# A change to a kernel

A Trainium2 kernel in raw Bass. Each change is traced through the code before it is run; then its result is given, and at the end why.

## The inputs

The reference program's inputs, by name, type and shape:

~~~text
L0_attn_x: float32 [4, 2048, 256]
L0_attn_Wq_down: float32 [256, 1024]
L0_attn_Wk_down: float32 [256, 1024]
L0_attn_Wv_down: float32 [256, 1024]
L0_attn_Wq_up_c: float32 [64, 8]
L0_attn_Wq_up_e: float32 [64, 8]
L0_attn_Wk_up_c: float32 [64, 8]
L0_attn_Wk_up_e: float32 [64, 8]
L0_attn_Wv_up: float32 [64, 16]
L0_attn_Wc: float32 [256, 256]
L0_ffn_W_fc: float32 [1024, 256]
L0_ffn_ln_w: float32 [1024]
L0_ffn_ln_b: float32 [1024]
L0_ffn_W_proj: float32 [256, 1024]
~~~

## The kernel

This version passes the check below. Parts that the changes do not touch are left out, as marked.

~~~python
import concourse.bass as bass
from concourse import mybir
from contextlib import ExitStack
fp32 = mybir.dt.float32
fp16 = mybir.dt.float16
bf16 = mybir.dt.bfloat16
ALU = mybir.AluOpType
ACT = mybir.ActivationFunctionType
AX = mybir.AxisListType
P = 128
B, T, C = 4, 2048, 256
H, L, DH = 16, 64, 16
HID = 1024
CC = C // P
HC = HID // P
CH = 512
NCH = B * T // CH
SUB = CH // P
TC = T // CH
G = 4
NQ = B * H // G
QB = H // G
PARTS = 2
ROW = 64
SHIFT = 64.0
LN_EPS = 1e-5
W_EPS = 1e-6
STRIP = 32
def grant(eng, *credits):
    for sem, value in credits:
        eng.nop().then_inc(sem, value)
class Steps:
    def __init__(self, eng, sem, per):
        self.eng, self.sem, self.per, self.n, self.base = eng, sem, per, 0, 0
    def start(self, turn):
        self.base, self.n = turn * self.per, 0
    def done(self, instruction):
        self.n += 1
        instruction.then_inc(self.sem, 1)
    def wait(self):
        self.eng.wait_ge(self.sem, self.base + self.n)
# ... lines 42 to 48 left out
    eng.wait_ge(sem, count)
def make_weights(nc, io, w):
    with ExitStack() as ctx:
        def sb(name, shape, dt=fp32):
            return ctx.enter_context(nc.sbuf_tensor(name, shape, dt))
        def sem(name):
            return ctx.enter_context(nc.semaphore(name))
        down = [sb(f"w_down{m}", [P, CC, H * L]) for m in range(3)]
        downT = sb("w_downT", [P, H // 2, C])
        up = [sb(f"w_up{m}", [P, 16]) for m in range(3)]
        upd = [sb(f"w_upd{m}", [P, 2, DH]) for m in range(3)]
        fc = sb("w_fc_raw", [P, HC, C])
        pj = sb("w_proj_raw", [P, CC, HID])
        fneg = sb("w_fneg", [P, HC, C], fp16)
        fter = sb("w_fter", [P, HC, C], fp16)
        pneg = sb("w_pneg", [P, CC, HID], fp16)
# ... lines 65 to 72 stand in the diff
        thr = sb("w_thr", [P, 2])
        nthr = sb("w_nthr", [P, 2])
        ones = sb("w_ones", [P, P])
        pmax = sb("w_pmax", [P, 3])
        prec = sb("w_prec", [P, 3])
        qkrec = sb("w_qkrec", [P, 1])
        wqk = sb("w_qk_raw", [P, CC, 4 * P])
        wv = sb("w_v_raw", [P, CC, C])
# ... lines 81 to 92 stand in the diff
        s_upd = sem("w_upd_ready")
        s_asum = sem("w_asum_ready")
        s_sum = sem("w_sum_ready")
        s_ter = sem("w_ternary_ready")
        s_tp = sem("w_transposed")
        s_tpr = sem("w_transposed_read")
        s_fo = sem("w_folded")
        s_for = sem("w_folded_read")
        s_th = sem("w_ternary_transposed")
        s_thr = sem("w_ternary_transposed_read")
        s_cs = sem("w_column_sums")
        s_wmax = sem("w_wmax_rows")
        s_wall = sem("w_wmax_all")
        s_pmax = sem("w_projection_max_rows")
        s_pall = sem("w_projection_max_all")
        s_qkrec = sem("w_qk_reciprocal")
        s_qscale = sem("w_qk_scale")
        block = ctx.enter_context(nc.Block())
# ... lines 111 to 134 stand in the diff
            pool.memset(idh[:, :], 0.0).then_inc(s_pool, 1)
            pool.wait_ge(s_pool, 2)
            for m in (w["ident"], idh):
                pool.affine_select(out=m[:, :], in_=m[:, :], compare_op=ALU.not_equal, fill=1.0, base=0,
                                   pattern=[[-1, P]], channel_multiplier=1).then_inc(s_const, 1)
            pool.memset(ones[:, :], 1.0).then_inc(s_const, 1)
            pool.memset(w["mhalf"][:, :], -0.5).then_inc(s_const, 1)
            pool.memset(w["strip"][:, :, :, :], 0.0).then_inc(s_pool, 1)
# ... lines 143 to 155 stand in the diff
            for m in range(3):
                me.done(dve.memset(upd[m][:, :, :], 0.0))
            dve.wait_ge(s_const, 2)
            me.done(dve.tensor_reduce(out=w["mean_cols"][:, :], in_=w["ident"][:, :].rearrange("p (a k) -> p k a", k=2), axis=AX.X,
# ... lines 160 to 170 stand in the diff
                for half in range(2):
                    r = slice(64 * half, 64 * half + 64)
                    if m == 2:
                        dve.tensor_copy(upd[m][r, half, :], up[m][r, :]).then_inc(s_upd, 1)
                        continue
# ... lines 176 to 181 stand in the diff
            me.done(dve.tensor_scalar(nthr[:, :], thr[:, :], -1.0, None, ALU.mult))
            me.wait()
            for n, (raw, neg, ter) in enumerate(((fc, fneg, fter), (pj, pneg, pter))):
                flat = [t[:, :, :].rearrange("p a b -> p (a b)") for t in (raw, neg, ter)]
                me.done(dve.tensor_scalar(flat[1], flat[0], nthr[:, n:n + 1], None, ALU.is_lt))
# ... lines 187 to 193 stand in the diff
            me.done(dve.tensor_scalar(w["wmax"][:, :], w["wall"][:, :], 1e-30, None, ALU.max))
# ... lines 195 to 235 stand in the diff
                for k in range(4):
                    act.wait_ge(s_tp, 4 * m + k + 1)
                    if m and k == 0:
                        act.wait_ge(s_fo, 2 * m)
                    act.activation(downT[:, 2 * k:2 * k + 2, :],
                                   tp[k % 2][:, :].rearrange("p (a c) -> p a c", a=2), ACT.Copy).then_inc(s_tpr, 1)
                for cc in range(CC):
                    act.wait_ge(s_fo, 2 * m + cc + 1)
                    if m == 2:
                        act.activation(wv[:, cc, :], fo[cc][:, 0:C], ACT.Copy).then_inc(s_for, 1)
                        continue
                    scale = float(DH) ** -0.5 if m == 0 else 1.0
                    base = m * 2 * P
                    src = fo[cc][:, 0:H * DH].rearrange("p (h e) -> p h e", e=DH)
                    act.activation(wqk[:, cc, base:base + P].rearrange("p (h e) -> p h e", e=8),
                                   src[:, :, 0:8], ACT.Copy, scale=scale)
                    for g in range(2):
                        i = act.activation(
# ... lines 254 to 267 stand in the diff
                        for cc in range(CC):
                            i = pe.transpose(tp[k % 2][:, a * C + cc * P:a * C + (cc + 1) * P],
                                             down[m][:, cc, (2 * k + a) * P:(2 * k + a + 1) * P], w["ident"][:, :])
                    i.then_inc(s_tp, 1)
                pe.wait_ge(s_tpr, 4 * m + 4)
                if m == 0:
                    pe.wait_ge(s_upd, 10)
                n = 2 * DH
                for cc in range(CC):
                    if m:
                        pe.wait_ge(s_for, 2 * (m - 1) + cc + 1)
                    for hp in range(H // 2):
                        i = pe.matmul(fo[cc][:, hp * n:(hp + 1) * n], lhsT=downT[:, hp, cc * P:(cc + 1) * P],
# ... lines 281 to 309 stand in the diff
        def sb(name, shape, dt=fp32):
            return ctx.enter_context(nc.sbuf_tensor(name, shape, dt))
        def sem(name):
            return ctx.enter_context(nc.semaphore(name))
        X, x_loaded = w["X"], w["x_loaded"]
        xn = sb("xn", [P, SUB, C])
        xh = sb("xh", [P, CC, CH], fp16)
        xl = sb("xl", [P, CC, CH], fp16)
        st6 = sb("st6", [P, SUB, 6])
        mv = sb("mv", [P, SUB, 2])
        ve = sb("ve", [P, SUB])
        rstd = sb("rstd", [P, SUB])
        nmr = sb("nmr", [P, SUB])
        part = [sb(f"part{i}", [P, PARTS, CH], fp16) for i in range(4)]
        rope = sb("rope", [P, CH])
        rot = sb("rot", [P, CH])
# ... lines 326 to 331 left out
        fmm = sb("fmm", [P, SUB])
# ... lines 333 to 337 left out
        bank = [ctx.enter_context(nc.psum_tensor(f"bank{i}", [P, CH], fp32)) for i in range(8)]
        stats_ready = sem("stats_ready")
        rstd_ready = sem("rstd_ready")
        fvar_ready = sem("fvar_ready")
        frs_ready = sem("frs_ready")
        xn_ready = sem("xn_ready")
# ... lines 344 to 363 left out
        ffn_read = sem("ffn_read")
# ... lines 365 to 370 left out
        x_v = io["x"].rearrange("(n s p) c -> n p s c", p=P, s=SUB)
# ... lines 372 to 376 left out
        def _(sp):
            grant(sp, (R_ready, 1), (R_stored, 16), (v_stored, 16), (part_stored, 16))
            def body(ch, par):
                sp.wait_ge(xn_ready, ch + 1)
                sp.wait_ge(xc_ready, ch + 1)
                if not isinstance(ch, int):
                    sp.dma_start(X[par][:, None, :, :], x_v[bass.ds(ch + 2, 1), :, :, :].rearrange("n p s c -> p n s c"))\
                        .then_inc(x_loaded[par], 16)
                b, t = ch // TC, ch % TC
                def store_part(m, tile):
# ... lines 387 to 391 left out
                    for a in range(PARTS):
                        for p0, n, e0, ne in rows:
                            dst = qk_v[m][a, bass.ds(b, 1), :, e0:e0 + ne, bass.ds(t * CH, CH)]
                            sp.dma_start(dst, part[2 * m + tile][p0:p0 + n, a, :]).then_inc(part_stored, 16)
# ... lines 396 to 403 left out
                sp.dma_start(R_v[bass.ds(ch, 1), :, :, :].rearrange("n p s c -> p n s c"), R[:, None, :, :])\
                    .then_inc(R_stored, 16)
            with sp.Fori(0, NCH // 2 - 1) as i2:
                for par in range(2):
                    body(i2 * 2 + par, par)
            load_qk(sp, scr, 0, w["Q0"], w["K0"], w["qk_loaded0"])
            for par in range(2):
                body(NCH - 2 + par, par)
            for k in range(2):
                sp.wait_ge(x_loaded[k], 16 * (NCH // 2))
            sp.wait_ge(part_stored, 16 + 16 * STORES * NCH)
        @block.gpsimd
        def _(pool):
            def rsqrt(out, in_):
                return pool.tensor_tensor(out=out[:, :], in0=in_[:, :], in1=w["mhalf"][:, :], op=ALU.pow)
            def add_constant(par, loaded):
                pool.wait_ge(x_loaded[par], loaded)
# ... lines 421 to 432 stand in the diff
                    add_constant(1 - par, i2 * 16 + 16 + 16 * par)
                pool.wait_ge(fvar_ready, ch + 1)
                rsqrt(frs, fve).then_inc(frs_ready, 1)
            with pool.Fori(0, NCH // 2 - 1) as i2:
                for par in range(2):
                    body(i2, par, False)
            for par in range(2):
                body(NCH // 2 - 1, par, par == 1)
        @block.vector
        def _(dve):
            me = Steps(dve, steps, 13)
            spare = dve.alloc_register("spare_of_dve")
            def stats(x, loaded, count):
                dve.wait_ge(loaded, count)
                for s in range(SUB):
                    i = dve.bn_stats(st6[:, s, :], x[:, s, :])
                me.done(i)
                wait_apart(dve, spare, steps, me.base + me.n, x_loaded[0], 16)
                for s in range(SUB):
                    i = dve.bn_aggr(mv[:, s, :], st6[:, s, :])
                me.done(i)
                me.wait()
                dve.tensor_scalar(ve[:, :], mv[:, :, 1], LN_EPS, None, ALU.add).then_inc(stats_ready, 1)
            def normalise(x, count):
                dve.wait_ge(rstd_ready, count)
                me.done(dve.scalar_tensor_tensor(out=nmr[:, :], in0=mv[:, :, 0], scalar=-1.0, in1=rstd[:, :],
                                                 op0=ALU.mult, op1=ALU.mult))
                me.wait()
                for s in range(SUB):
                    i = dve.tensor_scalar(xn[:, s, :], x[:, s, :], rstd[:, s:s + 1], nmr[:, s:s + 1],
                                          ALU.mult, ALU.add)
                i.then_inc(xn_ready, 1)
            def low_x(turn):
                for cc in range(CC):
                    dve.wait_ge(xT_ready, turn * CC + cc + 1)
                    dve.tensor_tensor(out=xl[:, cc, :], in0=bank[4 + cc][:, :], in1=xh[:, cc, :], op=ALU.subtract)\
                        .then_inc(xl_ready, 1)
            def low_g(ch, hc):
                dve.wait_ge(gh_ready, ch * HC + hc + 1)
                dve.scalar_tensor_tensor(out=gl[:, hc, :], in0=g[:, hc, 0, :], scalar=w["lnw"][:, hc:hc + 1],
                                         in1=gh[:, hc, :], op0=ALU.mult, op1=ALU.subtract).then_inc(gl_ready, 1)
            def read_plain(m, ch):
                dve.wait_ge(part_stored, ch * (16 * STORES) + 16)
                dve.wait_ge(high_ready, ch * 2 + m + 1)
                dve.scalar_tensor_tensor(out=part[2 * m][:, 1, :], in0=bank[2 * m][:, :], scalar=w["qscale"][:, 0:1],
                                         in1=part[2 * m][:, 0, :], op0=ALU.mult, op1=ALU.subtract).then_inc(qk_read, 1)
            def read_rotated(m, ch, t):
                src = bank[2 * m + 1]
                dve.wait_ge(qk_ready, ch * 4 + 2 * m + 2)
                dve.scalar_tensor_tensor(out=rope[:, :], in0=src[:, :], scalar=w["qscale"][:, 0:1], in1=w["cos"][:, t],
                                         op0=ALU.mult, op1=ALU.mult)
                for p0 in (0, 64):
                    i = dve.scalar_tensor_tensor(out=rot[64 - p0:128 - p0, :], in0=src[p0:p0 + 64, :],
                                                 scalar=w["qscale"][p0:p0 + 64, 0:1], in1=w["sin"][p0:p0 + 64, t],
                                                 op0=ALU.mult, op1=ALU.mult)
                i.then_inc(qk_read, 1)
            def split_rotated(m, ch):
                dst = part[2 * m + 1]
                dve.wait_ge(qk_read, ch * 4 + 2 * m + 2)
                me.done(dve.tensor_tensor(out=rope[:, :], in0=rope[:, :], in1=rot[:, :], op=ALU.add))
                me.wait()
                me.done(dve.tensor_copy(dst[:, 0, :], rope[:, :]))
                me.wait()
# ... lines 496 to 509 stand in the diff
                if not last:
                    stats(X[1 - par], x_loaded[1 - par], i2 * 16 + 16 + 16 * par)
                for hc in range(2, 5):
# ... lines 513 to 519 stand in the diff
                low_g(ch, 7)
                read_rotated(0, ch, t)
                read_plain(1, ch)
                split_rotated(0, ch)
                dve.wait_ge(part_ready, ch * 2 + 1)
                read_rotated(1, ch, t)
                if not last:
                    low_x(ch + 1)
                split_rotated(1, ch)
                for s in range(SUB):
                    dve.wait_ge(ffn_ready, ch * 4 + s + 1)
                    me.done(dve.tensor_copy(fst[:, s, :], bank[s][:, C:C + 2]))
                    me.wait()
                    dve.scalar_tensor_tensor(out=ft[:, s, :], in0=w["NB"][:, :], scalar=fst[:, s, 0:1],
                                             in1=bank[s][:, 0:C], op0=ALU.mult, op1=ALU.add).then_inc(ffn_read, 1)
                me.done(dve.tensor_tensor(out=fmm[:, :], in0=fst[:, :, 0], in1=fst[:, :, 0], op=ALU.mult))
                me.wait()
                dve.scalar_tensor_tensor(out=fve[:, :], in0=fst[:, :, 1], scalar=LN_EPS, in1=fmm[:, :],
                                         op0=ALU.add, op1=ALU.subtract).then_inc(fvar_ready, 1)
                dve.wait_ge(frs_ready, ch + 1)
                me.done(dve.tensor_scalar(frw[:, :], frs[:, :], w["wmax"][:, 0:1], None, ALU.mult))
                me.wait()
                dve.wait_ge(ffn_read, ch * 4 + 8)
# ... lines 543 to 556 left out
        def _(act):
            def xT_evac(turn):
                for cc in range(CC):
                    act.wait_ge(xT_in_psum, turn * 2 + cc + 1)
                    act.activation(xh[:, cc, :], bank[4 + cc][:, :], ACT.Copy).then_inc(xT_ready, 1)
            def high(m, ch):
                act.wait_ge(part_stored, ch * (16 * STORES) + 16)
                act.wait_ge(qk_ready, ch * 4 + 2 * m + 1)
                act.activation(part[2 * m][:, 0, :], bank[2 * m][:, :], ACT.Copy, scale=w["qscale"][:, 0:1]).then_inc(high_ready, 1)
            def strips_evac(ch):
                act.wait_ge(strips_summed, ch + 1)
                act.activation(strips[:, :], strip_bank[:, :], ACT.Copy).then_inc(strips_ready, 1)
            xT_evac(0)
            def body(ch, last):
                for hc in range(HC + 1):
                    if hc < HC:
                        act.wait_ge(h_ready, ch * HC + hc + 1)
                        act.activation(g[:, hc, 0, :], hidden_bank[hc % 2][:, :], ACT.Gelu).then_inc(h_read, 1)
                    if hc:
                        act.wait_ge(h_read, ch * HC + hc + 2)
                        act.activation(gh[:, hc - 1, :], g[:, hc - 1, 0, :], ACT.Copy, scale=w["lnw"][:, hc - 1:hc])\
                            .then_inc(gh_ready, 1)
                        act.activation(g[:, hc - 1, 1, :], g[:, hc - 1, 0, :], ACT.Square).then_inc(g2_ready, 1)
# ... lines 580 to 583 left out
                for k in range(2):
                    act.wait_ge(v_ready, ch * 2 + k + 1)
                    act.activation(Vs[:, 2 * k:2 * k + 2, :], hidden_bank[k][:, :].rearrange("p (s c) -> p s c", s=2),
                                   ACT.Copy, scale=w["pall"][:, 2:3]).then_inc(v_read, 1)
# ... lines 588 to 594 left out
        def _(pe):
            def transposes(turn):
                pe.wait_ge(xn_ready, turn + 1)
# ... lines 598 to 607 left out
            def sum_strips(ch):
                pe.wait_ge(g2_ready, ch * HC + HC)
# ... lines 610 to 615 left out
            def query_keys(ch, t, cc):
                if cc == 0:
                    pe.wait_ge(ffn_read, ch * 4 + t + 1)
# ... lines 619 to 629 left out
            def body(ch, last):
                pe.wait_ge(xl_ready, ch * CC + CC)
                for hc in range(HC):
                    if hc >= HC // 2:
                        query_keys(ch, (hc - HC // 2) // 2, hc % 2)
                    pe.wait_ge(h_read, ch * HC + hc + 1)
# ... lines 636 to 642 left out
                pe.wait_ge(h_read, (ch + 1) * HC + 2)
# ... lines 644 to 652 left out
                pe.wait_ge(gl_ready, ch * HC + HC)
# ... lines 654 to 666 left out
ST, SM, PT = 2, 3, 8
SLOTS = 3
# ... lines 669 to 770 left out
def load_qk(sp, scr, quad, q, k, loaded):
    b, hq = quad // QB, quad % QB
    for name, dst, rows in (("Q", q, QROWS), ("K", k, KROWS)):
        for r, a in enumerate(rows):
            src = scr[name].rearrange("a b (q p g e) t -> a b q g e p t", p=G // 2, g=2, e=DH)[a]
# ... lines 776 to 781 left out
def attention(nc, io, w, scr):
    with ExitStack() as ctx:
        def sb(name, shape, dt=fp32):
            return ctx.enter_context(nc.sbuf_tensor(name, shape, dt))
        def sem(name):
            return ctx.enter_context(nc.semaphore(name))
        Q = [w["Q0"]] + [sb(f"Q{i}", [P, G // 2, T], fp16) for i in range(1, SLOTS)]
        K = [w["K0"]] + [sb(f"K{i}", [P, G // 2, T], fp16) for i in range(1, SLOTS)]
        Vr = sb("V_raw", [P, T // P, G * DH])
        V = [sb(f"V{i}", [P, T // P, G, 2 * DH]) for i in range(VSLOTS)]
# ... lines 792 to 794 left out
        ones = sb("ones_b", [P, CH], fp16)
# ... lines 796 to 815 left out
        sm = [ctx.enter_context(nc.psum_tensor(f"sm{i}", [P, CH], fp32)) for i in range(SM)]
        pv = ctx.enter_context(nc.psum_tensor("pv", [P, CH], fp32))
# ... lines 818 to 878 left out
        def _(sp):
            def load_v(quad):
                src = scr["V"].rearrange("n (j p) d -> n p j d", p=P)
                src = src[quad] if isinstance(quad, int) else \
# ... lines 883 to 890 left out
            def load_kc(quad):
                b, hq = quad // QB, quad % QB
                sp.wait_ge(differed, quad) if quad else sp.wait_ge(kc_made, 1)
                for r, a in enumerate(KROWS):
                    src = scr["K"].rearrange("a b (q p g e) t -> a b q g e p t", p=G // 2, g=2, e=DH)[1 - a]
                    for g in range(2):
                        sp.dma_start(KC[ROW * g + r * DH:ROW * g + (r + 1) * DH, :, :], src[b, hq, g, :, :, 0:2 * CH]).then_inc(kc_loaded, 16)
            def load_m(quad, slot, n, last=False):
# ... lines 899 to 902 left out
                for r, src in enumerate((mh[n], ml[n])):
                    for g in range(2):
                        for hp in range(G // 2):
                            first = (g * (G // 2) + hp) * rows
                            sp.dma_start(Q[slot][ROW * g + KD + r:ROW * g + KD + r + 1, hp, cs[0] * CH:(cs[-1] + 1) * CH],
                                         src[first:first + rows, :]).then_inc(m_loaded, 16)
            def move(quad, half):
# ... lines 910 to 914 left out
                for h in range(G):
                    row, first = 2 * DH * h, G * DH * (quad % 2) + DH * h
# ... lines 917 to 925 left out
            def spread_inverse(quad, half):
# ... lines 927 to 930 left out
                for h in range(G):
                    first = G * DH * (quad % 2) + DH * h
                    sp.dma_start(spread[half][first:first + DH, :], scr["I"][k, h:h + 1, :].to_broadcast([DH, WIDE])).then_inc(inverse_spread, 16)
            def move_third():
# ... lines 935 to 940 left out
                for h in range(G):
                    row, first = 2 * DH * h, G * DH * (quad % 2) + DH * h
                    sp.dma_start(Yc[quad // QB % 2][first:first + DH, quad % QB // 2, t], Y[row:row + DH, t]).then_inc(y_moved, 16)
            def invert_third():
# ... lines 945 to 950 left out
                for h in range(G):
                    first = G * DH * (quad % 2) + DH * h
# ... lines 953 to 1019 left out
        def _(pool):
# ... lines 1021 to 1023 left out
            pool.affine_select(out=mask[:, CH - P:], in_=mask[:, CH - P:], compare_op=ALU.is_ge, fill=-1e30, base=0,
                               pattern=[[-1, P]], channel_multiplier=1).then_inc(consts, 1)
# ... lines 1026 to 1031 left out
            def difference_of_keys(quad, slot, loaded):
                base = 5 * quad
# ... lines 1034 to 1050 left out
            def normalise(quad, half):
                pool.wait_ge(inverse_spread, 16 * G * (2 * quad + half + 1))
                y = Yc[quad // QB % 2][:, quad % QB // 2, WIDE * half:WIDE * (half + 1)]
                pool.tensor_tensor(out=y, in0=y, in1=spread[half][:, :], op=ALU.mult).then_inc(normed, 1)
# ... lines 1055 to 1064 left out
            def body(quad, slot, last):
                d = 0
                for n, (c, j, width) in enumerate(order):
# ... lines 1068 to 1075 left out
                    if n == SUB * 3 and not last:
                        turn, nxt = quad // SLOTS, (slot + 1) % SLOTS
# ... lines 1078 to 1082 left out
                    for u in (2 * n, 2 * n + 1):
                        x = prob[(slot * UNITS + u) % PT][:, :, 0:P]
                        wait_apart(pool, spare, exp_done, unit_done(quad, NUMBERS[last][u]), pool_steps, 1)
                        pool.affine_select(out=x, in_=x, compare_op=ALU.is_ge, fill=0.0, base=0,
                                           pattern=[[0, 2], [1, P]], channel_multiplier=-1).then_inc(masked, 1)
# ... lines 1088 to 1096 left out
        def _(act):
# ... lines 1098 to 1103 left out
            def evac(quad, c):
# ... lines 1105 to 1108 left out
                act.activation(Y[:, c * CH:(c + 1) * CH], pv[:, :], ACT.Copy).then_inc(pv_read, 1)
# ... lines 1110 to 1135 left out
            act.activation(ynT[:, :], sm[((NQ - 1) % SLOTS * NE + e) % SM][:, :], ACT.Copy).then_inc(sm_read, 1)
        @block.vector
        def _(dve):
            spare = dve.alloc_register("spare_of_dve_a")
            def reduce_rows(n):
# ... lines 1141 to 1143 left out
                dve.tensor_reduce(out=out, in_=pm[:, :, t, 0:cs[-1] + 1], axis=AX.X, op=ALU.max).then_inc(m_ready, 1)
            def split_rows(quad, slot, e, n, nth):
# ... lines 1146 to 1150 left out
                dve.tensor_scalar(mh[n][:, :], x, -1.0 / SHIFT, None, ALU.mult).then_inc(mrow_hi, 1)
# ... lines 1152 to 1154 left out
            def invert(k):
                dve.wait_ge(sums_loaded, 16 * k + 16)
                dve.reciprocal(inverse[:, :], sums[:, :]).then_inc(inverted, 1)
            def add(quad, slot, e, g, s):
# ... lines 1159 to 1164 left out
                dve.tensor_tensor(out=residual(g)[:, s, :], in0=residual(g)[:, s, :], in1=x[:, 0:C], op=ALU.add).then_inc(sm_read, 1)
            def take(quad, slot, e, last):
# ... lines 1167 to 1192 left out
                else:
                    dve.wait_ge(sm_ready, quad * NE + e + 1)
                    dve.tensor_reduce(out=pm[:, row, t, k:k + 1], in_=x, axis=AX.X, op=ALU.max).then_inc(sm_read, 1)
# ... lines 1196 to 1199 left out
            dve.tensor_reduce(out=low_rows[:, :], in_=cols, axis=AX.XY, op=ALU.add).then_inc(apart_made, 1)
            dve.wait_ge(apart_made, 1)
            dve.tensor_scalar(low_rows[:, :], low_rows[:, :], -1.0, None, ALU.mult).then_inc(low_rows_made, 1)
# ... lines 1203 to 1228 left out
            dve.reciprocal(rec[:, :, :], turned[:, :, :, DH]).then_inc(rec_ready, 1)
# ... lines 1230 to 1237 left out
            for k in range(2):
# ... lines 1239 to 1241 left out
                dve.tensor_tensor(out=residual(g)[:, t, :], in0=residual(g)[:, t, :], in1=x[:, :].rearrange("p (s c) -> p s c", s=SUB // 2),
                                  op=ALU.add).then_inc(sm_read, 1)
        @block.tensor
        def _(pe):
# ... lines 1246 to 1256 left out
            def fill(quad, slot, e):
# ... lines 1258 to 1309 left out
            pe.matmul(pv[:, 0:1], lhsT=w["ident"][:, :], rhs=w["ident"][:, 0:1], start=True, stop=True).then_inc(exp_done, ST)
            pe.matmul(pv[:, 0:1], lhsT=w["ident"][:, :], rhs=w["ident"][:, 0:1], start=True, stop=True).then_inc(pair_used, PT // 2)
# ... lines 1312 to 1320 left out
            def body(quad, slot, last):
                nxt = (slot + 1) % SLOTS
                pe.wait_ge(v_placed, quad + 1)
                if not last:
                    turn = quad // SLOTS
                    pe.wait_ge(qk_loaded[nxt], (turn + (2 if nxt == 0 else 1)) * (16 * LOADS))
# ... lines 1327 to 1360 left out
                i.then_inc(sm_ready, 1)
def build(nc, io):
    scr = {
        "Q": nc.dram_tensor("scratch_q", (PARTS, B, H * DH, T), fp16).ap(),
        "K": nc.dram_tensor("scratch_k", (PARTS, B, H * DH, T), fp16).ap(),
        "V": nc.dram_tensor("scratch_v", (NQ, T, G * DH), fp32).ap(),
        "R": nc.dram_tensor("scratch_r", (B * T, C), fp32).ap(),
        "L": nc.dram_tensor("scratch_l", (2 * NQ, G, WIDE), fp32).ap(),
        "I": nc.dram_tensor("scratch_i", (2 * NQ, G, WIDE), fp32).ap(),
    }
    with ExitStack() as ctx:
        w = {"ident": ctx.enter_context(nc.sbuf_tensor("ident", [P, P], fp32)),
             "Q0": ctx.enter_context(nc.sbuf_tensor("Q0", [P, G // 2, T], fp16)),
             "K0": ctx.enter_context(nc.sbuf_tensor("K0", [P, G // 2, T], fp16)),
             "qk_loaded0": ctx.enter_context(nc.semaphore("qk_loaded0")),
             "Rt": [ctx.enter_context(nc.sbuf_tensor(f"Rt{i}", [P, SUB, C], fp32)) for i in range(2)],
# ... lines 1377 to 1383 stand in the diff
                                    ("WVh", [P, CC, C], fp16), ("WVl", [P, CC, C], fp16), ("WF", [P, CC, HID], fp16), ("WP", [P, HC, C], fp16),
                                    ("NB", [P, C], fp32), ("CB", [P, C], fp32), ("cos", [P, T], fp32), ("sin", [P, T], fp32)):
                w[name] = early.enter_context(nc.sbuf_tensor("w" + name, shape, dt))
            w["X"] = [early.enter_context(nc.sbuf_tensor(f"x{i}", [P, SUB, C], fp32)) for i in range(2)]
            w["x_loaded"] = [early.enter_context(nc.semaphore(f"x_loaded{i}")) for i in range(2)]
            make_weights(nc, io, w)
            project_and_feed_forward(nc, io, w, scr)
        attention(nc, io, w, scr)
_INS = {"x": "L0_attn_x", "Wq_down": "L0_attn_Wq_down", "Wk_down": "L0_attn_Wk_down", "Wv_down": "L0_attn_Wv_down",
        "Wq_up_c": "L0_attn_Wq_up_c", "Wq_up_e": "L0_attn_Wq_up_e", "Wk_up_c": "L0_attn_Wk_up_c",
        "Wk_up_e": "L0_attn_Wk_up_e", "Wv_up": "L0_attn_Wv_up", "Wc": "L0_attn_Wc", "W_fc": "L0_ffn_W_fc",
        "ln_w": "L0_ffn_ln_w", "ln_b": "L0_ffn_ln_b", "W_proj": "L0_ffn_W_proj"}
def _rope_tables():
    import numpy as np
    half = DH // 2
# ... lines 1399 to 1403 left out
def kernel(**inputs):
# ... lines 1405 to 1409 left out
    arrays, io = {}, {}
    for short, name in _INS.items():
        arrays[f"in_{short}"] = _np.ascontiguousarray(inputs[name])
    shape = arrays["in_x"].shape
    arrays["in_x"] = arrays["in_x"].reshape(-1, shape[-1])
    arrays["in_cos"], arrays["in_sin"] = _rope_tables()
    for name, a in arrays.items():
        io[name[3:]] = nc.dram_tensor(name, a.shape, _mybir.dt.from_np(a.dtype), kind="ExternalInput").ap()
    io["out"] = nc.dram_tensor("out_0", arrays["in_x"].shape, _mybir.dt.float32, kind="ExternalOutput").ap()
# ... lines 1419 to 1421 left out
~~~

## The check

Each version is built for the chip and then run in the instruction-level simulator with its race detector on. The run must end, and the outputs must be finite and agree with the reference within bounds. A version can fail by a data race, a semaphore race, a deadlock, NaN or inf, wrong values, a read of memory that it has not written, or a refusal by the build. The simulator fills memory that was never written with NaN and refuses most reads of bytes that still belong to an earlier tile.

## Change 1, to the kernel above

~~~diff
--- before.py
+++ after.py
@@ -65,8 +65,14 @@
         pter = sb("w_pter", [P, CC, HID], fp16)
         lnw = sb("w_lnw", [P, HC])
         lnb = sb("w_lnb", [P, HC])
-        wb = sb("w_bias_rows", [P, HC, C])
-        ww = sb("w_scale_rows", [P, HC, C])
+        wpb = sb("w_proj_b", [P, HC, C], bf16)
+        lnwb = sb("w_lnwb", [P, 2, HC])
+        ln3 = sb("w_ln_parts", [P, 2, 3, HC], bf16)
+        choice = sb("w_choice", [6, 2, P])
+        sums6 = sb("w_sums_parts", [6, C])
+        st0 = sb("w_st", [P, SUB, 6])
+        mv0 = sb("w_mv", [P, SUB, 2])
+        ve0 = sb("w_ve", [P, SUB])
         wrec = sb("w_wrec", [P, 1])
         wmax = sb("w_wmax", [P, 1])
         asum = sb("w_asum", [P, 2])
@@ -81,12 +87,19 @@
         idh = sb("w_idh", [P, P], fp16)
         tp = [ctx.enter_context(nc.psum_tensor(f"wp_t{i}", [P, CH], fp32)) for i in range(2)]
         fo = [ctx.enter_context(nc.psum_tensor(f"wp_f{i}", [P, CH], fp32)) for i in range(2)]
-        th = [ctx.enter_context(nc.psum_tensor(f"wp_h{i}", [P, 1024], fp16)) for i in range(2)]
+        th = [ctx.enter_context(nc.psum_tensor(f"wp_h{i}", [P, 1024], fp16)) for i in range(3)]
         sm = ctx.enter_context(nc.psum_tensor("wp_s", [P, CH], fp32))
         s_down = [sem(f"w_down_loaded{m}") for m in range(3)]
         s_up = sem("w_up_loaded")
         s_ff = sem("w_ff_loaded")
         s_misc = sem("w_misc_loaded")
+        s_ln = sem("w_ln_loaded")
+        s_choice = sem("w_choice_ready")
+        s_parts = sem("w_ln_parts_ready")
+        s_rows = sem("w_column_sum_parts")
+        s_rowsr = sem("w_column_sum_parts_read")
+        s_ve = sem("w_variance_ready")
+        s_rstd = sem("w_rstd_ready")
         s_const = sem("w_const_ready")
         s_pool = sem("w_pool_steps")
         s_dve = sem("w_dve_steps")
@@ -111,24 +124,27 @@
         ups = [("Wq_up_c", "Wq_up_e"), ("Wk_up_c", "Wk_up_e"), ("Wv_up",)]
         @block.sync
         def _(sp):
-            sp.dma_start(fc[:, :, :], io["W_fc"].rearrange("(p a) c -> p a c", a=HC)).then_inc(s_ff, 16)
-            sp.dma_start(pj[:, :, :], io["W_proj"].rearrange("(a p) h -> p a h", p=P)).then_inc(s_ff, 16)
+            x_v = io["x"].rearrange("(n s p) c -> n p s c", p=P, s=SUB)
+            def load_down(m, name):
+                sp.dma_start(down[m][:, :, :], io[name].rearrange("(a p) n -> p a n", p=P)).then_inc(s_down[m], 16)
+            load_down(0, "Wq_down")
             for m, names in enumerate(ups):
                 for half in range(2):
                     for k, name in enumerate(names):
                         wide = io[name].shape[1]
                         sp.dma_start(up[m][64 * half:64 * half + 64, k * wide:(k + 1) * wide],
                                      io[name]).then_inc(s_up, 16)
-            for m, name in enumerate(("Wq_down", "Wk_down", "Wv_down")):
-                sp.dma_start(down[m][:, :, :], io[name].rearrange("(a p) n -> p a n", p=P)).then_inc(s_down[m], 16)
-            sp.dma_start(lnw[:, :], io["ln_w"].rearrange("(p a) -> p a", a=HC)).then_inc(s_misc, 16)
-            sp.dma_start(lnb[:, :], io["ln_b"].rearrange("(p a) -> p a", a=HC)).then_inc(s_misc, 16)
+            sp.dma_start(fc[:, :, :], io["W_fc"].rearrange("(p a) c -> p a c", a=HC)).then_inc(s_ff, 16)
+            sp.dma_start(pj[:, :, :], io["W_proj"].rearrange("(a p) h -> p a h", p=P)).then_inc(s_ff, 16)
+            load_down(1, "Wk_down")
+            sp.dma_start(lnw[:, :], io["ln_w"].rearrange("(p a) -> p a", a=HC)).then_inc(s_ln, 16)
+            sp.dma_start(lnb[:, :], io["ln_b"].rearrange("(p a) -> p a", a=HC)).then_inc(s_ln, 16)
+            sp.dma_start(w["X"][0][:, :, :], x_v[0]).then_inc(w["x_loaded"][0], 16)
+            load_down(2, "Wv_down")
             sp.dma_start(w["cos"][:, :], io["cos"]).then_inc(s_misc, 16)
             sp.dma_start(w["sin"][:, :], io["sin"]).then_inc(s_misc, 16)
-            x_v = io["x"].rearrange("(n s p) c -> n p s c", p=P, s=SUB)
-            for k in range(2):
-                sp.dma_start(w["X"][k][:, :, :], x_v[k]).then_inc(w["x_loaded"][k], 16)
-            sp.wait_ge(s_misc, 64)
+            sp.dma_start(w["X"][1][:, :, :], x_v[1]).then_inc(w["x_loaded"][1], 16)
+            sp.wait_ge(s_misc, 32)
         @block.gpsimd
         def _(pool):
             pool.memset(w["ident"][:, :], 0.0).then_inc(s_pool, 1)
@@ -143,13 +159,23 @@
             pool.wait_ge(s_pool, 3)
             for k in range(2):
                 pool.memset(w["strip"][:, k, :, k:k + 1], 1.0).then_inc(s_const, 1)
+            pool.memset(choice[:, 0, :], -1.0).then_inc(s_pool, 1)
+            pool.memset(choice[:, 1, :], 1.0).then_inc(s_pool, 1)
+            pool.wait_ge(s_pool, 5)
+            for v in range(2):
+                pool.affine_select(out=choice[:, v, :], in_=choice[:, v, :], compare_op=ALU.is_ge, fill=0.0,
+                                   base=-3 if v else 2, pattern=[[0, P]], channel_multiplier=1 if v else -1).then_inc(s_choice, 1)
             pool.wait_ge(s_wmax, 1)
             pool.partition_all_reduce(w["wall"][:, :], wmax[:, :], P, bass.bass_isa.ReduceOp.max).then_inc(s_wall, 1)
+            pool.wait_ge(s_ve, 1)
+            pool.wait_ge(s_const, 6)
+            pool.tensor_tensor(out=w["rstd0"][:, :], in0=ve0[:, :], in1=w["mhalf"][:, :], op=ALU.pow).then_inc(s_rstd, 1)
+            pool.wait_ge(s_pmax, 2)
+            pool.partition_all_reduce(w["pall"][:, 0:2], pmax[:, 0:2], P, bass.bass_isa.ReduceOp.max).then_inc(s_pall, 1)
+            pool.wait_ge(s_qkrec, 1)
+            pool.tensor_tensor(out=w["qscale"][:, :], in0=qkrec[:, :], in1=w["mhalf"][:, 0:1], op=ALU.pow).then_inc(s_qscale, 1)
             pool.wait_ge(s_pmax, 3)
-            pool.partition_all_reduce(w["pall"][:, :], pmax[:, :], P, bass.bass_isa.ReduceOp.max).then_inc(s_pall, 1)
-            pool.wait_ge(s_qkrec, 1)
-            pool.wait_ge(s_const, 6)
-            pool.tensor_tensor(out=w["qscale"][:, :], in0=qkrec[:, :], in1=w["mhalf"][:, 0:1], op=ALU.pow).then_inc(s_qscale, 1)
+            pool.partition_all_reduce(w["pall"][:, 2:3], pmax[:, 2:3], P, bass.bass_isa.ReduceOp.max).then_inc(s_pall, 1)
         @block.vector
         def _(dve):
             me = Steps(dve, s_dve, 0)
@@ -160,11 +186,6 @@
                                       op=ALU.add))
             me.wait()
             me.done(dve.tensor_scalar(w["mean_cols"][:, :], w["mean_cols"][:, :], 2.0 / (STRIP * HID), None, ALU.mult))
-            dve.wait_ge(s_ff, 32)
-            dve.tensor_reduce(out=asum[:, 0:1], in_=fc[:, :, :], axis=AX.XY, op=ALU.add,
-                              apply_absolute_value=True).then_inc(s_asum, 1)
-            dve.tensor_reduce(out=asum[:, 1:2], in_=pj[:, :, :], axis=AX.XY, op=ALU.add,
-                              apply_absolute_value=True).then_inc(s_asum, 1)
             dve.wait_ge(s_up, 16 * 10)
             me.wait()
             for m in range(3):
@@ -176,6 +197,11 @@
                     eo = up[m][r, 8:16].rearrange("p (d g) -> p g d", g=2)
                     dve.tensor_copy(upd[m][r, half, 0:8], up[m][r, 0:8]).then_inc(s_upd, 1)
                     dve.tensor_copy(upd[m][r, half, 8:16].rearrange("p (g d) -> p g d", g=2), eo).then_inc(s_upd, 1)
+            dve.wait_ge(s_ff, 32)
+            dve.tensor_reduce(out=asum[:, 0:1], in_=fc[:, :, :], axis=AX.XY, op=ALU.add,
+                              apply_absolute_value=True).then_inc(s_asum, 1)
+            dve.tensor_reduce(out=asum[:, 1:2], in_=pj[:, :, :], axis=AX.XY, op=ALU.add,
+                              apply_absolute_value=True).then_inc(s_asum, 1)
             dve.wait_ge(s_sum, 1)
             me.done(dve.tensor_scalar(thr[:, :], sm[:, 0:2], 0.5 / (HID * C), 0.5 * W_EPS, ALU.mult, ALU.add))
             me.wait()
@@ -187,7 +213,7 @@
                 me.wait()
                 dve.scalar_tensor_tensor(out=flat[2], in0=flat[0], scalar=thr[:, n:n + 1], in1=flat[1],
                                          op0=ALU.is_gt, op1=ALU.subtract).then_inc(s_ter, 1)
-            dve.wait_ge(s_misc, 64)
+            dve.wait_ge(s_ln, 32)
             dve.tensor_reduce(out=wmax[:, :], in_=lnw[:, :], axis=AX.X, op=ALU.max, apply_absolute_value=True)\
                 .then_inc(s_wmax, 1)
             dve.wait_ge(s_wall, 1)
@@ -195,41 +221,68 @@
             me.wait()
             me.done(dve.reciprocal(wrec[:, :], w["wmax"][:, :]))
             me.wait()
-            me.done(dve.tensor_scalar(w["lnw"][:, :], lnw[:, :], wrec[:, 0:1], None, ALU.mult))
+            dve.tensor_scalar(w["lnw"][:, :], lnw[:, :], wrec[:, 0:1], None, ALU.mult)
+            dve.tensor_scalar(lnwb[:, 0, :], lnw[:, :], wrec[:, 0:1], None, ALU.mult)
+            me.done(dve.tensor_copy(lnwb[:, 1, :], lnb[:, :]))
             me.wait()
+            dve.wait_ge(w["x_loaded"][0], 16)
+            for s in range(SUB):
+                i = dve.bn_stats(st0[:, s, :], w["X"][0][:, s, :])
+            me.done(i)
+            for j in range(3):
+                me.done(dve.tensor_copy(ln3[:, :, j, :], lnwb[:, :, :]))
+                me.wait()
+                if j < 2:
+                    me.done(dve.tensor_tensor(out=lnwb[:, :, :], in0=lnwb[:, :, :], in1=ln3[:, :, j, :], op=ALU.subtract))
+                    me.wait()
+            for s in range(SUB):
+                i = dve.bn_aggr(mv0[:, s, :], st0[:, s, :])
+            i.then_inc(s_parts, 1)
+            dve.wait_ge(s_parts, 1)
+            dve.tensor_scalar(ve0[:, :], mv0[:, :, 1], LN_EPS, None, ALU.add).then_inc(s_ve, 1)
             for n in range(2):
                 dve.wait_ge(s_th, n + 1)
-                dve.tensor_copy(w["WF"][:, n, :], th[n % 2][:, :]).then_inc(s_thr, 1)
-            for n in range(2):
-                dve.wait_ge(s_th, 3 + n)
-                for k in range(4):
-                    hc = 4 * n + k
-                    src = th[n % 2][:, k * C:(k + 1) * C]
-                    dve.tensor_copy(w["WP"][:, hc, :], src)
-                    dve.tensor_scalar(ww[:, hc, :], src, w["lnw"][:, hc:hc + 1], None, ALU.mult)
-                    i = dve.tensor_scalar(wb[:, hc, :], src, lnb[:, hc:hc + 1], None, ALU.mult)
-                i.then_inc(s_thr, 1)
-            dve.wait_ge(s_for, 6)
+                dve.tensor_copy(w["WF"][:, n, :], th[n][:, :]).then_inc(s_thr, 1)
+            dve.wait_ge(s_rstd, 1)
+            me.done(dve.scalar_tensor_tensor(out=w["nmr0"][:, :], in0=mv0[:, :, 0], scalar=-1.0, in1=w["rstd0"][:, :],
+                                             op0=ALU.mult, op1=ALU.mult))
             raws = [wqk[:, :, 0:2 * P], wqk[:, :, 2 * P:4 * P], wv[:, :, :]]
             highs = [w["WQKh"][:, :, 0:2 * P], w["WQKh"][:, :, 2 * P:4 * P], w["WVh"][:, :, :]]
             lows = [w["WQKl"][:, :, 0:2 * P], w["WQKl"][:, :, 2 * P:4 * P], w["WVl"][:, :, :]]
-            for m in range(3):
+            def row_max(m):
+                dve.wait_ge(s_for, 2 * m + 2)
                 dve.tensor_reduce(out=pmax[:, m:m + 1], in_=raws[m], axis=AX.XY, op=ALU.max, apply_absolute_value=True).then_inc(s_pmax, 1)
-            dve.wait_ge(s_pall, 1)
-            me.done(dve.tensor_scalar(w["pall"][:, :], w["pall"][:, :], 1e-30, None, ALU.max))
+            def reciprocals(part, turn):
+                dve.wait_ge(s_pall, turn)
+                me.done(dve.tensor_scalar(w["pall"][:, part], w["pall"][:, part], 1e-30, None, ALU.max))
+                me.wait()
+                me.done(dve.reciprocal(prec[:, part], w["pall"][:, part]))
+                me.wait()
+            def split(ms):
+                for m in ms:
+                    me.done(dve.tensor_scalar(highs[m], raws[m], prec[:, m:m + 1], None, ALU.mult))
+                me.wait()
+                for m in ms:
+                    i = dve.scalar_tensor_tensor(out=lows[m], in0=raws[m], scalar=prec[:, m:m + 1], in1=highs[m],
+                                                 op0=ALU.mult, op1=ALU.subtract)
+                me.done(i)
+            def projection_rows(n):
+                dve.wait_ge(s_th, 3 + n)
+                src = th[2 - 2 * n][:, :].rearrange("p (k c) -> p k c", c=C)
+                dve.tensor_copy(w["WP"][:, 4 * n:4 * n + 4, :], src)
+                dve.tensor_copy(wpb[:, 4 * n:4 * n + 4, :], src).then_inc(s_thr, 1)
+            row_max(0)
+            row_max(1)
+            projection_rows(0)
+            reciprocals(slice(0, 2), 1)
+            dve.tensor_tensor(out=qkrec[:, :], in0=prec[:, 0:1], in1=prec[:, 1:2], op=ALU.mult).then_inc(s_qkrec, 1)
+            split((0, 1))
+            projection_rows(1)
+            row_max(2)
+            reciprocals(slice(2, 3), 2)
+            split((2,))
             me.wait()
-            me.done(dve.reciprocal(prec[:, :], w["pall"][:, :]))
-            me.wait()
-            dve.tensor_tensor(out=qkrec[:, :], in0=prec[:, 0:1], in1=prec[:, 1:2], op=ALU.mult).then_inc(s_qkrec, 1)
-            for m in range(3):
-                me.done(dve.tensor_scalar(highs[m], raws[m], prec[:, m:m + 1], None, ALU.mult))
-            me.wait()
-            for m in range(3):
-                dve.scalar_tensor_tensor(out=lows[m], in0=raws[m], scalar=prec[:, m:m + 1], in1=highs[m], op0=ALU.mult, op1=ALU.subtract)
             dve.wait_ge(s_qscale, 1)
-            dve.wait_ge(s_cs, 1)
-            dve.tensor_scalar(w["NB"][:, :], sm[:, 0:C], -1.0, None, ALU.mult)
-            dve.tensor_copy(w["CB"][:, :], sm[:, C:2 * C]).then_inc(s_cs, 1)
         @block.scalar
         def _(act):
             for m in range(3):
@@ -254,14 +307,20 @@
                             wqk[:, cc, base + P + 64 * g:base + P + 64 * (g + 1)].rearrange("p (h d) -> p h d", d=4),
                             src[:, :, 8 + 4 * g:12 + 4 * g], ACT.Copy, scale=scale)
                     i.then_inc(s_for, 1)
+            act.wait_ge(s_rows, 1)
+            act.activation(sums6[:, :], sm[0:6, 0:C], ACT.Copy).then_inc(s_rowsr, 1)
+            act.wait_ge(s_cs, 1)
+            act.activation(w["NB"][:, :], tp[0][:, 0:C], ACT.Copy)
+            act.activation(w["CB"][:, :], tp[1][:, 0:C], ACT.Copy).then_inc(s_rowsr, 1)
+            act.wait_ge(s_rowsr, 2)
         @block.tensor
         def _(pe):
             pe.wait_ge(s_const, 3)
-            pe.wait_ge(s_asum, 2)
-            pe.matmul(sm[:, 0:2], lhsT=ones[:, :], rhs=asum[:, :], start=True, stop=True).then_inc(s_sum, 1)
-            def fold(m):
+            def fold(m, between=None):
                 pe.wait_ge(s_down[m], 16)
                 for k in range(4):
+                    if k == 2 and between is not None:
+                        between()
                     if 4 * m + k >= 2:
                         pe.wait_ge(s_tpr, 4 * m + k - 1)
                     for a in range(2):
@@ -281,29 +340,38 @@
                                       rhs=upd[m][:, :, :].rearrange("p a n -> p (a n)"), start=True, stop=True)
                     i.then_inc(s_fo, 1)
             def transpose_fc():
-                pe.wait_ge(s_ter, 2)
+                pe.wait_ge(s_ter, 1)
                 for cc in range(CC):
                     for hc in range(HC):
                         i = pe.transpose(th[cc][:, hc * P:(hc + 1) * P], fter[:, hc, cc * P:(cc + 1) * P], idh[:, :])
                     i.then_inc(s_th, 1)
-            def transpose_proj():
+            def transpose_proj(n):
                 pv = pter[:, :, :].rearrange("p a (q k) -> p a k q", k=HC)
-                for n in range(2):
-                    pe.wait_ge(s_thr, n + 1)
-                    for k in range(4):
-                        for oc in range(2):
-                            i = pe.transpose(th[n][:, k * C + oc * P:k * C + (oc + 1) * P], pv[:, oc, 4 * n + k, :], idh[:, :])
-                    i.then_inc(s_th, 1)
+                if n == 0:
+                    pe.wait_ge(s_ter, 2)
+                else:
+                    pe.wait_ge(s_thr, 1)
+                for k in range(4):
+                    for oc in range(2):
+                        i = pe.transpose(th[2 - 2 * n][:, k * C + oc * P:k * C + (oc + 1) * P], pv[:, oc, 4 * n + k, :], idh[:, :])
+                i.then_inc(s_th, 1)
             fold(0)
+            pe.wait_ge(s_asum, 2)
+            pe.matmul(sm[:, 0:2], lhsT=ones[:, :], rhs=asum[:, :], start=True, stop=True).then_inc(s_sum, 1)
+            fold(1)
             transpose_fc()
-            fold(1)
-            transpose_proj()
-            fold(2)
+            transpose_proj(0)
+            fold(2, lambda: transpose_proj(1))
+            parts = ln3[:, :, :, :].rearrange("p v j h -> p (v j) h")
+            pe.wait_ge(s_parts, 1)
             pe.wait_ge(s_thr, 4)
             for hc in range(HC):
-                pe.matmul(sm[:, 0:C], lhsT=ones[:, :], rhs=ww[:, hc, :], start=hc == 0, stop=hc == HC - 1)
-            for hc in range(HC):
-                i = pe.matmul(sm[:, C:2 * C], lhsT=ones[:, :], rhs=wb[:, hc, :], start=hc == 0, stop=hc == HC - 1)
+                i = pe.matmul(sm[0:6, 0:C], lhsT=parts[:, :, hc], rhs=wpb[:, hc, :], start=hc == 0, stop=hc == HC - 1)
+            i.then_inc(s_rows, 1)
+            pe.wait_ge(s_choice, 2)
+            pe.wait_ge(s_rowsr, 1)
+            for v in range(2):
+                i = pe.matmul(tp[v][:, 0:C], lhsT=choice[:, v, :], rhs=sums6[:, :], start=True, stop=True)
             i.then_inc(s_cs, 1)
 def project_and_feed_forward(nc, io, w, scr):
     with ExitStack() as ctx:
@@ -421,12 +489,10 @@
                 pool.tensor_tensor(out=xc[par][:, :, :], in0=X[par][:, :, :],
                                    in1=w["CB"][:, None, :].to_broadcast([P, SUB, C]), op=ALU.add).then_inc(xc_ready, 1)
             add_constant(0, 16)
-            pool.wait_ge(stats_ready, 1)
-            rsqrt(rstd, ve).then_inc(rstd_ready, 1)
             def body(i2, par, last):
                 ch = i2 * 2 + par
                 if not last:
-                    pool.wait_ge(stats_ready, ch + 2)
+                    pool.wait_ge(stats_ready, ch + 1)
                     rsqrt(rstd, ve).then_inc(rstd_ready, 1)
                 pool.wait_ge(R_ready, ch + 1)
                 if not last:
@@ -496,14 +562,14 @@
                 dve.tensor_tensor(out=dst[:, 1, :], in0=rope[:, :], in1=dst[:, 0, :], op=ALU.subtract)\
                     .then_inc(part_ready, 1)
             dve.memset(xn[:, 0, 0:1], 0.0).then_inc(ffn_read, 4)
-            stats(X[0], x_loaded[0], 16)
-            normalise(X[0], 1)
+            dve.wait_ge(x_loaded[0], 16)
+            for s in range(SUB):
+                i = dve.tensor_scalar(xn[:, s, :], X[0][:, s, :], w["rstd0"][:, s:s + 1], w["nmr0"][:, s:s + 1], ALU.mult, ALU.add)
+            i.then_inc(xn_ready, 1)
             low_x(0)
-            first = me.n
             def body(i2, par, last):
                 ch = i2 * 2 + par
                 me.start(ch)
-                me.base = me.base + first
                 t = bass.ds((ch % TC) * CH, CH)
                 for hc in range(2):
                     low_g(ch, hc)
@@ -513,7 +579,7 @@
                     low_g(ch, hc)
                 if not last:
                     dve.wait_ge(xT_in_psum, ch * 2 + 2)
-                    normalise(X[1 - par], ch + 2)
+                    normalise(X[1 - par], ch + 1)
                 low_g(ch, 5)
                 read_plain(0, ch)
                 low_g(ch, 6)
@@ -1377,7 +1443,7 @@
              "v_stored": ctx.enter_context(nc.semaphore("v_stored")),
              "R_stored": ctx.enter_context(nc.semaphore("R_stored"))}
         with ExitStack() as early:
-            for name, shape, dt in (("mhalf", [P, SUB], fp32), ("mean_cols", [P, 2], fp32), ("strip", [P, 2, STRIP // 2, 2], fp32),
+            for name, shape, dt in (("mhalf", [P, SUB], fp32), ("rstd0", [P, SUB], fp32), ("nmr0", [P, SUB], fp32), ("mean_cols", [P, 2], fp32), ("strip", [P, 2, STRIP // 2, 2], fp32),
                                     ("WQKh", [P, CC, 4 * P], fp16), ("WQKl", [P, CC, 4 * P], fp16), ("qscale", [P, 1], fp32),
                                     ("pall", [P, 3], fp32),
                                     ("lnw", [P, HC], fp32), ("wmax", [P, 1], fp32), ("wall", [P, 1], fp32),
~~~

### Trace

1. The diff in order.
 - Buffers: `wb`, `ww` go; `wpb`, `lnwb`, `ln3`, `choice`, `sums6`, `st0`, `mv0`, `ve0` come.
 - `th` grows to three banks; seven semaphores are added.
 - SP: loads are reordered; `lnw`/`lnb` move to `s_ln`; the last `s_misc` wait becomes 32.
 - Pool: `choice`, `rstd0`, and a two-part `pall` reduction.
 - DVE, weights: absolute sums move later; bf16 parts, first-chunk statistics, and a pipelined `row_max`/`split`/`projection_rows` come in.
 - ACT: evacuates `sums6`, `NB`, `CB`.
 - PE: new order, with a callback inside `fold(2)`.
 - Second phase: the first chunk's `stats`/`normalise` is replaced by `rstd0`/`nmr0`; counts drop by one.
 - `build`: two [128,4] fp32 tensors.

2. Space. PSUM: `tp` 2, `fo` 2, `th` 3, `sm` 1, which is 8 banks of 8. A `th` tile is 1024 fp16, or 2048 bytes, one bank. In SBUF 16 KiB per partition leaves (`wb`, `ww`) and `wpb` adds 4 KiB; the rest is about 3 KiB at most. It fits.

3. Loads. `s_ln` gets 2 x 16 and DVE waits 32 before touching `lnw` or `lnb`. `s_misc` gets `cos` and `sin`, 32. `s_up` has 5 names x 2 halves x 16 = 160, matching `16 * 10`. X[0] is covered by `dve.wait_ge(w["x_loaded"][0], 16)`.

4. Pool. `strip` brings `s_pool` to 3, the `choice` memsets to 5, and the wait is 5. For v=0 the condition 2-p >= 0 keeps -1 on rows 0 to 2; for v=1, p-3 >= 0 keeps 1 on rows 3 to 5. `(v j)` puts the scale parts in rows 0 to 2 and the bias parts in rows 3 to 5, so `tp[0]` gets the negative scale sum and `tp[1]` the bias sum. Six `s_const` increments precede the `pow`. Signs and rows agree.

5. bf16 parts. Each round copies `lnwb` into `ln3`, waits, subtracts, waits. Three 8-bit pieces cover the fp32 significand, and the ternary weights are exact in bf16. `s_parts` sits on the last `bn_aggr`, after all those waits, so PE's `s_parts` wait covers `ln3`. `st0` was finished by the step count that the first `me.wait()` in the loop reaches. No precision loss follows.

6. Could the `th` banks be overwritten early? `transpose_fc` fills 0 and 1 (`s_th` 1, 2). `transpose_proj(0)` fills bank 2 (`s_th` 3). `transpose_proj(1)` refills bank 0 after `s_thr` >= 1, the completed `WF` copy from bank 0. `projection_rows` raises `s_thr` to 3 and 4, and PE waits 4 before reading `wpb`. `sm` is rewritten only after that, long after DVE read `thr` from it. `tp` is rewritten after `fold(2)` waited `s_tpr` 12. Each reuse has its wait.

7. Deadlock? PE: fold 0, `s_asum`, fold 1, `s_ter`, fold 2 with `s_thr` 1 in the middle. DVE: `s_upd` reaches 10 before the absolute sums, so fold 0 can finish; `s_sum` then frees the ternaries. `WF` needs `s_th` 1 and 2, already issued by PE ahead of fold 2. `row_max(0)` and `row_max(1)` need `s_for` 2 and 4, from folds 0 and 1. `projection_rows(1)` needs `s_th` 4, issued inside fold 2, and `row_max(2)` then needs `s_for` 6. Pool's order `s_wmax`, `s_ve`, `s_pmax` 2, `s_qkrec`, `s_pmax` 3 matches DVE's. ACT's `s_rows`, then PE's `s_rowsr` 1, then `s_cs`, is a chain. There is no cycle.

8. `pall`: columns 0:2 and 2:3 are reduced separately. DVE waits `s_pall` 1, then 2, before each part. `highs` is waited on before `lows` reads it, and the last `me.wait()` covers `lows` and `nmr0`. ACT ends with `s_rowsr` 2. These are ordered.

9. Second-phase counts. One body does 2 (stats) + 1 (normalise) + 4 (two `split_rotated`) + 4 (`fst`) + 1 + 1 = 13, equal to `Steps(dve, steps, 13)`. With nothing counted before the body, base 0 at ch 0, 13 at ch 1 and 195 at ch 15 are right without `first`. Stats in body ch now make `stats_ready` ch+1; Pool waits ch+1 and raises `rstd_ready` to ch+1, which `normalise(..., ch + 1)` awaits. The last body skips all of them.

10. The removed block's waits. Before the change, `dve.memset(xn[:, 0, 0:1], 0.0).then_inc(ffn_read, 4)` was followed by `stats`, which held `me.wait()`, and by `normalise` with two more waits, before `xn` was written. Now the neighbour is `dve.wait_ge(x_loaded[0], 16)` and then, at s = 0, `dve.tensor_scalar(xn[:, s, :], ...)`. Its output starts at `xn[:, 0, 0]`, exactly the element that the memset writes. Is the memset known to be finished? `x_loaded[0]` is raised by a DMA in the earlier phase and is already 16, so it says nothing of the memset. Its only increment is on `ffn_read`, which DVE does not await before this write.

11. Does queue order alone settle that? The Trainium skill's VectorE page says that the pipeline drain is no visibility fence, and that an instruction not held starts before earlier ones have finished. Its measurements concern reads after writes; it does not state that two overlapping writes are safe. Other printed lines put waits at such same-engine pairs: `upd` memset, `me.wait()`, then copies into `upd`; `strip` zeroed, `wait_ge(s_pool, 3)`, then ones; and `dve.wait_ge(part_ready, ch * 2 + 1)` before `rope` is overwritten. Here the pair is left bare. The later write would ordinarily land last, so the numbers should be right, but nothing orders the two accesses.

12. Weighing. Banks, counts, values and the wait graph all close. One place does not: two writes of `xn[:, 0, 0]` on DVE without a wait, on every schedule and at the start of the second phase. If the race detector counts overlapping writes of one engine, it reports there first; if it takes queue order as enough, the version passes. The forecast is a data race, with real doubt about that treatment.

Verdict before the run: it fails with a data race (chance of passing: 43 in 100).

### Result

The version failed with a data race.

~~~text
RaceCondition: Single-core race (core 0)
WRITE(xn) without proper synchronization with prior op WRITE(xn) which is DVE instruction #65, but this WRITE is only synchronized with DVE instructions through #64.
Prior Instruction I-814 : DVE Memset out=[dt.float32@xn_set:[[1024, 128], [1, 1]]] mode=Const constant=0  update:S[ffn_read]+=4
Current Instruction I-816 : DVE TensorScalarPtr wait:S[x_loaded0]>=16 out=[dt.float32@xn_set:[[1024, 128], [1, 256]]] in=[dt.float32@x0_set:[[1024, 128], [1, 256]], dt.float32@wrstd0_set:[[4, 128], [1, 1]], dt.float32@wnmr0_set:[[4, 128], [1, 1]]] op0=AluOpType.mult reverse0=False op1=AluOpType.add reverse1=False apply_transpose=False is_tensor_scalar_addr=False is_scalar_tensor_tensor=False is_tensor_tensor_scan=False negate_second_output=False 
~~~

## Trying a fix

Step 10 found this fault. In the message, I-814 is the memset of `xn[:, 0, 0:1]`, DVE instruction #65; I-816 is the first `dve.tensor_scalar(xn[:, s, :], ...)`, synchronized only through #64. Its `x_loaded0` wait covers the loaded chunk, whereas the memset raises `ffn_read` by 4.

~~~diff
--- before.py
+++ after.py
@@ -563,4 +563,5 @@
                     .then_inc(part_ready, 1)
             dve.memset(xn[:, 0, 0:1], 0.0).then_inc(ffn_read, 4)
+            dve.wait_ge(ffn_read, 4)
             dve.wait_ge(x_loaded[0], 16)
             for s in range(SUB):
~~~

`ffn_read` reaches 4 only through the memset's own increment, because the later ones come from DVE instructions behind this wait. The first write of `xn` is then ordered after the memset, and no deadlock or change of count follows. Space is unchanged. The remaining risk is a second fault later in the new first-chunk path or in left-out lines; the printed waits there close, so a pass is likely. Chance of passing: 88 in 100.

The patched version passed the check.

The run confirms that `dve.wait_ge(ffn_read, 4)` closes the race and that the check finds no second fault behind it; the patched version was not run on a chip. It cures the fault and keeps the whole change. The forecast's "only through the memset's own increment" leans on left-out lines, which the printed `dve.wait_ge(ffn_read, ch * 4 + 8)` fits.

## Why change 1 failed

The rule, from the message: a DVE write that overlaps an earlier DVE write needs an explicit drain between the two or a wait that can pass only once the earlier write has completed; DVE's queue order does not count.

In the passing kernel the `me.wait()` lines in `stats(X[0], x_loaded[0], 16)` and `normalise(X[0], 1)` awaited DVE instructions issued after the memset, which ordered the writes of `xn` after it.

Chip harm is unclear: the Trainium skill's VectorE page denies that the drain is a visibility fence, but its measured cases are reads after writes.

The trace in hindsight. The forecast was right. Step 10 decided it by asking which waits left with `stats` and `normalise`, and step 11 found the pair bare.

Step 5 is false in "Each round copies `lnwb` into `ln3`, waits, subtracts, waits": under `if j < 2` there are three copies and two subtractions, and the last round ends at the `me.wait()` after its copy. Its finding stands.

Step 9's sum of 13 leans on lines 543 to 556, left out, and agrees with `Steps(dve, steps, 13)`. Step 11's "would ordinarily land last" is a guess. The failing run settles the open doubt: the checker does report two overlapping DVE writes that only queue order separates.

To carry over. When a change removes a block between two same-engine writes of one buffer, check whether that block's semaphore waits were what ordered them, including a dummy write used only to raise a semaphore.
